# A change to a kernel

A Trainium2 kernel in raw Bass. Each change is traced through the code before it is run; then its result is given, and at the end why.

## The inputs

The reference program's inputs, by name, type and shape:

~~~text
L0_attn_x: float32 [4, 1024, 1024]
L0_attn_Wq: float32 [1024, 1024]
L0_attn_Wk: float32 [256, 1024]
L0_attn_Wv: float32 [256, 1024]
L0_attn_Wo: float32 [1024, 1024]
L0_ffn_in_gamma: float32 [1024]
L0_ffn_in_beta: float32 [1024]
L0_ffn_agg_w: float32 [1024, 1024]
L0_ffn_agg_b: float32 [1024]
L0_ffn_pn_gamma: float32 [1024]
L0_ffn_pn_beta: float32 [1024]
L0_ffn_d1_w: float32 [1024, 4096]
L0_ffn_d1_b: float32 [4096]
L0_ffn_d2_w: float32 [4096, 1024]
L0_ffn_d2_b: float32 [1024]
L0_ffn_bc_w: float32 [1024, 1024]
L0_ffn_bc_b: float32 [1024]
L0_ffn_gate_w: float32 [1024, 1024]
L0_ffn_gate_b: float32 [1024]
L0_ffn_out_gamma: float32 [1024]
L0_ffn_out_beta: float32 [1024]
~~~

## The kernel

This version passes the check below. Parts that the changes do not touch are left out, as marked.

~~~python
from contextlib import ExitStack
import concourse.bass as bass
from concourse import mybir
F32 = mybir.dt.float32
F32R = mybir.dt.float32r
ACT = mybir.ActivationFunctionType
ALU = mybir.AluOpType
AX = mybir.AxisListType
P = 128
B, T, C = 4, 1024, 1024
HEADS, KV, HS = 16, 4, 64
WINDOW, SINK = 512, 4
HID = 4096
KB = C // P
TB = T // P
HB = HID // P
BANK = 512
WB = WINDOW // P
WIDE = (WB + 1) * P
NEG = -3.0e38
SCALE = HS ** -0.5
EPS_X, EPS_FFN = 1e-5, 1e-6
Q_TILES, K_TILES, V_TILES, O_TILES = 8, 2, 2, 8
# ... lines 24 to 26 left out
GROUP = HEADS // KV
UNITS = KV * TB
PT_SLOTS = 8
COLS = 32
def start_counted(eng, *sems, dma=False):
    for s in sems:
        eng.sem_inc(s, 16 if dma else 1)
def after(n):
    return n + 1
def landed(n):
    return 16 * n + 16
def blocks_of(qb):
    return min(qb + 1, WB + 1)
class LayerNormStats:
    def __init__(self, stats_done, var_done, rstd_done, eps_added, wait_over):
        self.wait_over = wait_over
        self.stats_done, self.var_done = stats_done, var_done
        self.rstd_done, self.eps_added = rstd_done, eps_added
def ln_statistics(dve, ln, n, src, rows, st, mv):
    for half in range(2):
        last = dve.bn_stats(st[0:rows, half, :], src[:, half * BANK:(half + 1) * BANK])
    last.then_inc(ln.stats_done, 1)
    dve.wait_ge(ln.stats_done, n + 1)
    dve.sem_inc(ln.wait_over, 1)
    dve.bn_aggr(mv[0:rows, :], st[0:rows, :, :]).then_inc(ln.var_done, 1)
def ln_rstd(pool, ln, n, mv, rstd, rows, eps, minus_half):
    pool.wait_ge(ln.var_done, n + 1)
    pool.tensor_tensor(rstd[0:rows, 1:2], mv[0:rows, 1:2], eps[0:rows, :], ALU.add).then_inc(ln.eps_added, 1)
    pool.wait_ge(ln.eps_added, n + 1)
    pool.tensor_tensor(rstd[0:rows, 0:1], rstd[0:rows, 1:2], minus_half[0:rows, :],
                       ALU.pow).then_inc(ln.rstd_done, 1)
def ln_apply(dve, ln, n, dst, src, mv, rstd, rows):
    dve.wait_ge(ln.rstd_done, n + 1)
    return dve.tensor_scalar(dst, src, mv[0:rows, 0:1], rstd[0:rows, 0:1], ALU.subtract, ALU.mult)
def prepare_weights(nc, WT, Wq, Wk, Wv):
    SLOTS = 4
    with ExitStack() as ctx:
        def sb(name, shape, dt):
            return ctx.enter_context(nc.sbuf_tensor(name, shape, dt))
        def sem(name):
            return ctx.enter_context(nc.semaphore(name))
# ... lines 68 to 70 left out
        turned = [ctx.enter_context(nc.psum_tensor(f"w_turned{s}", [P, C], F32)) for s in range(SLOTS)]
# ... lines 72 to 75 left out
        def source(t):
            W, row = (Wq, t) if t < K0 else (Wk, t - K0) if t < V0 else (Wv, t - V0)
            return W[row * P:row * P + P, :]
        TURNS = O0 // SLOTS
        with nc.Block() as block:
            @block.sync
            def _(sp):
                for t in range(O0):
                    sp.wait_ge(lo_ready, t + 1)
                    sp.dma_start(WT[t, :, :], split[t % SLOTS][:, :, :].rearrange("p a n -> p (a n)").bitcast(F32)
                                 ).then_inc(split_stored[t % SLOTS], 16)
                for s in range(SLOTS):
                    sp.wait_ge(split_stored[s], 16 * TURNS)
            @block.gpsimd
            def _(pool):
                pool.memset(ident[:, :], 0.0).then_inc(zeroed, 1)
                pool.wait_ge(zeroed, 1)
                pool.affine_select(out=ident[:, :], in_=ident[:, :], compare_op=ALU.not_equal, fill=1.0,
                                   base=0, pattern=[[-1, P]], channel_multiplier=1).then_inc(ident_ready, 1)
            @block.tensor
            def _(pe):
                pe.wait_ge(ident_ready, 1)
                for t in range(O0):
                    s = t % SLOTS
                    pe.wait_ge(raw_loaded[s], 16 * (t // SLOTS) + 16)
                    if t >= SLOTS:
                        pe.wait_ge(lo_ready, t - SLOTS + 1)
                    for c in range(KB):
                        last = pe.transpose(turned[s][:, bass.ts(c, P)], raw[s][:, bass.ts(c, P)], ident[:, :])
                    last.then_inc(transposed, 1)
            @block.scalar
            def _(act):
                for t in range(SLOTS):
                    act.dma_start(raw[t][:, :], source(t)).then_inc(raw_loaded[t], 16)
                for t in range(O0):
                    s = t % SLOTS
                    act.wait_ge(transposed, t + 1)
                    if t >= SLOTS:
                        act.wait_ge(split_stored[s], 16 * (t // SLOTS))
                    act.activation(split[s][:, 0, :], turned[s][:, :], ACT.Copy).then_inc(hi_ready, 1)
                    if t + SLOTS < O0:
                        act.dma_start(raw[s][:, :], source(t + SLOTS)).then_inc(raw_loaded[s], 16)
            @block.vector
            def _(dve):
                for t in range(O0):
                    s = t % SLOTS
                    dve.wait_ge(hi_ready, t + 1)
                    dve.tensor_tensor(split[s][:, 1, :], turned[s][:, :], split[s][:, 0, :].bitcast(F32),
                                      ALU.subtract).then_inc(lo_ready, 1)
def unit_of(s):
    return s // TB, s % TB
def has_sink(qb):
    return qb > WB
def turns_of(qb):
    return blocks_of(qb) + has_sink(qb)
def turns_before(u):
    b, s = divmod(u, UNITS)
    whole = sum(turns_of(qb) for qb in range(TB))
    return (KV * b + s // TB) * whole + sum(turns_of(qb) for qb in range(s % TB))
def blocks_before(u):
    b, s = divmod(u, UNITS)
    whole = sum(blocks_of(qb) for qb in range(TB))
    return (KV * b + s // TB) * whole + sum(blocks_of(qb) for qb in range(s % TB))
def unit_with_block(m):
    whole = sum(blocks_of(qb) for qb in range(TB))
    u, left = TB * (m // whole), m % whole
    while left >= blocks_of(u % TB):
        left -= blocks_of(u % TB)
        u += 1
    return u
def attend(nc, WT, Y, BC, x, in_gamma, in_beta, agg_w, agg_b, pn_gamma, pn_beta, d1_w, d1_b, d2_w, d2_b,
           bc_w, bc_b):
    with ExitStack() as ctx:
        def sb(name, shape, dt=F32):
            return ctx.enter_context(nc.sbuf_tensor(name, shape, dt))
        def ps(name, cols):
            return ctx.enter_context(nc.psum_tensor(name, [P, cols], F32))
        def sem(name):
            return ctx.enter_context(nc.semaphore(name))
        WIDTH = WIDE + SINK
# ... lines 156 to 166 left out
        pt = sb("pt", [P, PT_SLOTS, GROUP, P])
# ... lines 168 to 183 left out
        pt_sink = [small_rows[96:96 + SINK, BANK * n:BANK * n + BANK].rearrange("p (h q) -> p h q", h=GROUP)
                   for n in range(2)]
# ... lines 186 to 192 left out
        s_ps = [ps(f"s_ps{n}", 2 * BANK) for n in range(2)]
        t_ps, o_ps, j_ps, f_ps = ps("t_ps", BANK), ps("o_ps", BANK), ps("j_ps", BANK), ps("f_ps", BANK)
        f_cols = f_ps[:, 0:KB * B]
        small_loaded, bias_loaded, last_loaded = sem("small_loaded"), sem("bias_loaded"), sem("last_loaded")
# ... lines 197 to 212 left out
        inv_ready, normed = sem("inv_ready"), sem("normed")
        turned, pt_ready, pv_done, y_ready = sem("turned"), sem("pt_ready"), sem("pv_done"), sem("y_ready")
        fw_used, rows_ready, f_turned = sem("fw_used"), sem("rows_ready"), sem("f_turned")
        t_rows_ready, cols_ready = sem("t_rows_ready"), sem("cols_ready")
# ... lines 217 to 219 left out
        AGG_TILES = 4
        D1_TILES, D2_TILES = 16, 16
        STEP_TILES = D1_TILES + D2_TILES
        BC0 = AGG_TILES + B * STEP_TILES
        FW_ALL = BC0 + AGG_TILES
        d1_view = d1_w.rearrange("(k p) (c n) -> c k p n", p=P, c=2)
        pairs_of = [m.rearrange("(k two p) n -> k p two n", two=2, p=P) for m in (agg_w, d2_w, bc_w)]
        def fw_source(n):
            if n < AGG_TILES:
                return pairs_of[0][n]
            if n >= BC0:
                return pairs_of[2][n - BC0]
            t = (n - AGG_TILES) % STEP_TILES
            if t < D1_TILES:
                return d1_view[t // KB, t % KB]
            return pairs_of[1][t - D1_TILES]
        D1_STEPS = (0, 1, 2, 2, 3, 4, 5, 6)
        TILES_AT = {s: [] for s in range(UNITS)}
# ... lines 238 to 242 left out
        HIDDEN_AT = {7: 0, 15: 1}
        STEPS = 3 * KB
        FILL = ((0, 14), (14, STEPS), (0, 14), (14, STEPS))
        def piece_at(s):
            half, part = divmod(s, 4)
            piece = 2 * half + 2 + part // 2
            return (piece, *FILL[part]) if piece < 4 * KV else None
        def piece_end(s):
            found = piece_at(s)
            return found[0] if found and found[2] == STEPS else None
        def piece_bank(piece):
            return o_ps if piece == 1 else j_ps
        Q_LNS, LNS = 2, TB + 1
        with nc.Block() as block:
            @block.sync
            def _(sp):
                def fw_load(n):
                    if n >= FW_ALL:
                        return
                    if n >= 2:
                        sp.wait_ge(fw_used, n - 1)
                    two = n < AGG_TILES or n >= BC0 or (n - AGG_TILES) % STEP_TILES >= D1_TILES
                    dst = fw[n % 2][:, :].rearrange("p (two n) -> p two n", two=2) if two else fw[n % 2][:, :]
                    sp.dma_start(dst, fw_source(n)).then_inc(fw_loaded[n % 2], 16)
                def v_weights(slot):
                    sp.dma_start(w[:, slot, :].bitcast(F32), WT[V0 + slot, :, :]).then_inc(vw_loaded, 16)
                def k_weights():
                    for m in range(K_TILES):
                        sp.dma_start(kw[:, m, :].bitcast(F32), WT[K0 + m, :, :]).then_inc(kw_loaded, 16)
                def q_weights(g, slot):
                    sp.dma_start(w[:, slot, :].bitcast(F32), WT[2 * g + slot, :, :]).then_inc(w_loaded[slot], 16)
                def store_y(b, s):
                    g, qb = unit_of(s)
                    u = UNITS * b + s
                    sp.wait_ge(y_ready, u + 1)
                    sp.dma_start(Y[TB * b + qb, :, 2 * g:2 * g + 2, :],
                                 y[u % 2][:, :].rearrange("p (k q) -> p k q", q=P)).then_inc(y_stored[u % 2], 16)
# ... lines 280 to 295 left out
                for b in range(B):
# ... lines 297 to 300 left out
                    for s in range(UNITS + 2):
                        if 1 <= s < UNITS + 1:
                            for _ in TILES_AT[s - 1]:
                                fw_load(n)
                                n += 1
                        if s % TB in (2, 4) and s < UNITS:
                            g, slot = s // TB, s % TB // 2 - 1
                            sp.wait_ge(q_full, 4 * KV * b + 4 * g + 2 + slot + 1)
                            if g + 1 < KV:
                                q_weights(g + 1, slot)
                            elif b + 1 < B:
                                v_weights(slot)
                        if s == UNITS and b + 1 < B:
                            sp.wait_ge(scores_ready, GROUP * UNITS * (b + 1))
                            k_weights()
# ... lines 316 to 328 left out
            def _(pool):
# ... lines 330 to 345 left out
                pool.wait_ge(masks_ready, 2)
                pool.memset(mask4[:, 0:SINK], 0.0).then_inc(masks_ready, 1)
                ln_rstd(pool, ln, 0, mv[0], rstd[0], B, eps_x, minus_half)
                ln_rstd(pool, ln, 1, mv[1], rstd[1], B, eps_ffn, minus_half)
                for b in range(B):
                    for t in range(TB):
                        if t >= 2:
                            pool.wait_ge(x_turned, TB * b + t - 1)
                        elif b:
                            pool.wait_ge(turned, turns_before(UNITS * b - 1))
                        pool.dma_start(xn[t % 2], x[b, bass.ts(t, P), :]).then_inc(x_loaded[t % 2], 16)
                        if t >= 1:
# ... lines 358 to 364 left out
                    if b:
                        pool.wait_ge(k_sink_ready, b)
                    pool.tensor_copy(v_sink, v[0:SINK, 0, :, :]).then_inc(v_sink_ready, 1)
                    pool.wait_ge(v_sink_ready, b + 1)
                    pool.wait_ge(k_lo_ready, 4 * b + 2)
                    for k in (k_hi, k_lo):
                        for block_no in range(WB + 1, TB):
                            last = pool.tensor_copy(k[:, :, block_no, P:P + SINK], k[:, :, 0, 0:SINK])
                    last.then_inc(k_sink_ready, 1)
            @block.scalar
            def _(act):
                def copy_rows(tiles):
                    act.wait_ge(fw_used, tiles)
                    act.activation(rows[:, :], f_ps[:, :], ACT.Copy).then_inc(rows_ready, 1)
                def x_high(b, t):
                    act.wait_ge(x_turned, TB * b + t + 1)
                    act.activation(x_hi[:, :, bass.ts(t, P)], s_ps[t % 2][:, :].rearrange("p (k n) -> p k n", n=P),
                                   ACT.Copy).then_inc(x_hi_ready, 1)
                def v_copy(b, t):
                    act.wait_ge(v_full, TB * b + t + 1)
                    act.activation(v[:, t, :, :], t_ps[:, 0:KV * HS].rearrange("p (g d) -> p g d", d=HS),
                                   ACT.Copy).then_inc(v_ready, 1)
                def k_copies(b, n):
                    m, ch = n % 2, n // 2
                    act.wait_ge(k_full, 4 * b + n + 1)
                    for head in range(2):
                        for half in range(2):
                            last = act.activation(k_hi[HS * half:HS * half + HS, 2 * m + head, 4 * ch:4 * ch + 4, 0:P],
                                                  (j_ps, o_ps)[m][HS * head:HS * head + HS, :]
                                                  .rearrange("p (k n) -> p k n", n=P), ACT.Copy)
                    last.then_inc(k_hi_ready, 1)
                def q_copies(b, piece):
                    pair, ch = piece % 2, piece // 2 % 2
                    act.wait_ge(q_full, 4 * KV * b + piece + 1)
                    for head in range(2):
                        h = slice(HS * head, HS * head + HS)
                        last = act.activation(q[h, 2 * pair + head, bass.ts(ch, BANK)], piece_bank(piece)[h, :], ACT.Copy)
                    last.then_inc(q_hi_ready, 1)
                def take_turned(b, s, i):
                    _, qb = unit_of(s)
                    u = UNITS * b + s
                    act.wait_ge(turned, turns_before(u) + i + 1)
                    if i < blocks_of(qb):
                        m = blocks_before(u) + i
                        if m >= PT_SLOTS:
                            act.wait_ge(pv_done, unit_with_block(m - PT_SLOTS) + 1)
                        dst, src = pt[:, m % PT_SLOTS, :, :], t_ps[:, :]
                    else:
                        if u >= 2:
                            act.wait_ge(pv_done, u - 1)
                        dst, src = pt_sink[u % 2], t_ps[0:SINK, :]
                    act.activation(dst, src.rearrange("p (h q) -> p h q", q=P), ACT.Copy).then_inc(pt_ready, 1)
                def exponentials(b, s, head):
                    _, qb = unit_of(s)
                    u = UNITS * b + s
                    width = blocks_of(qb) * P + (SINK if has_sink(qb) else 0)
                    slot = GROUP * (u % 2) + head
                    act.wait_ge(masked, GROUP * u + head + 1)
                    act.activation(probs[:, slot, 0:width], probs[:, slot, 0:width], ACT.Exp,
                                   bias=neg_max[:, slot:slot + 1], scale=-1.0,
                                   accum_out=row_sum[:, slot:slot + 1]).then_inc(exp_done, 1)
                def step(b, s):
                    n = turns_of(unit_of(s - 1)[1]) if s else 0
                    if s == 2 * TB:
                        act.wait_ge(hid_ready, 2 * b + 2)
                        act.activation(cols_view, h_pre[:, :, :], ACT.Gelu).then_inc(gelu_done, 1)
                    for i in range(6):
                        if i < n:
                            take_turned(b, s - 1, i)
                        if 1 <= i < 5 and s < UNITS:
                            exponentials(b, s, i - 1)
                        if i == 2 and s in HIDDEN_AT:
                            copy_rows(AGG_TILES + STEP_TILES * b + KB * HIDDEN_AT[s] + KB)
                    if piece_end(s) is not None and s < UNITS:
                        q_copies(b, piece_end(s))
                for b in range(B):
                    for t in range(TB + 1):
                        if t < TB and not (b and t < 2):
                            x_high(b, t)
                        if t >= 1:
                            v_copy(b, t - 1)
                        if t == 5:
                            k_copies(b, 0)
                            k_copies(b, 1)
                            if b == 0:
                                copy_rows(AGG_TILES)
                    k_copies(b, 2)
                    k_copies(b, 3)
                    q_copies(b, 0)
                    q_copies(b, 1)
                    for s in range(UNITS):
                        step(b, s)
                    for i in range(6):
                        take_turned(b, UNITS - 1, i)
                        if i < 2 and b + 1 < B:
                            x_high(b + 1, i)
                    copy_rows(AGG_TILES + STEP_TILES * (b + 1))
                copy_rows(FW_ALL)
            @block.tensor
            def _(pe):
                pe.wait_ge(ident_ready, 1)
                pe.wait_ge(fold_ready, 1)
                def turn_rows(n):
                    pe.wait_ge(t_rows_ready, n + 1)
                    for k in range(KB):
                        last = pe.matmul(f_cols[:, B * k:B * k + B], small_rows[0:64, bass.ts(k, P)],
                                         ident[0:64, COLS:COLS + B], start=True, stop=True)
                    last.then_inc(f_turned, 1)
                def ffn_tile(n, first, start, stop):
                    pe.wait_ge(fw_loaded[n % 2], 16 * (n // 2) + 16)
                    for j in range(4):
                        last = pe.matmul(f_ps[COLS * j:COLS * j + COLS, :], cols[:, B * first[j]:B * first[j] + COLS],
                                         fw[n % 2][:, bass.ts(j, BANK)], start=start, stop=stop)
                    last.then_inc(fw_used, 1)
                def square_tile(n, k, tiles):
                    ffn_tile(n, (2 * k, 2 * k, 2 * k + 1, 2 * k + 1), k == 0, k == tiles - 1)
                def fold_rows(n):
                    pe.wait_ge(rows_ready, n + 1)
                    for ch in range(2):
                        last = pe.matmul(f_ps[COLS * ch:COLS * ch + B, :], fold[:, ch, :], rows[:, :], start=True, stop=True)
                    last.then_inc(folded, 1)
                def turn(b, t):
                    pe.wait_ge(xn_ready, TB * b + t + 1)
                    if t >= 2:
                        pe.wait_ge(x_lo_ready, TB * b + t - 1)
                    elif b:
                        pe.wait_ge(masked, GROUP * UNITS * b)
                    for c in range(KB):
                        last = pe.transpose(s_ps[t % 2][:, bass.ts(c, P)], xn[t % 2][:, bass.ts(c, P)], ident[:, :])
                    last.then_inc(x_turned, 1)
                def v_proj(b, t):
                    pe.wait_ge(x_lo_ready, TB * b + t + 1)
                    if t == 0:
                        pe.wait_ge(vw_loaded, 32 * b + 32)
                        if b:
                            pe.wait_ge(pt_ready, turns_before(UNITS * b))
                    else:
                        pe.wait_ge(v_ready, TB * b + t)
                    for c in range(KB):
                        for xs, wp in ((x_hi, 0), (x_hi, 1), (x_lo, 0)):
                            last = pe.matmul(t_ps[:, 0:KV * HS], xs[:, c, bass.ts(t, P)],
                                             w[:, :, wp * C + c * P:wp * C + c * P + P],
                                             start=(c == 0 and xs is x_hi and wp == 0), stop=(c == KB - 1 and xs is x_lo))
                    last.then_inc(v_full, 1)
                def proj(out, weights, ch, a, z):
                    for i in range(a, z):
                        c, m = divmod(i, 3)
                        wp, xs = ((0, x_hi), (0, x_lo), (1, x_hi))[m]
                        last = pe.matmul(out[:, :], weights[:, wp * C + c * P:wp * C + c * P + P],
                                         xs[:, c, bass.ts(ch, BANK)], start=i == 0, stop=i == STEPS - 1)
                    return last
                def k_proj(b, n):
                    m, ch = n % 2, n // 2
                    if n == 0:
                        pe.wait_ge(kw_loaded, 32 * b + 32)
                        if b:
                            pe.wait_ge(y_ready, UNITS * b)
                    if n == 2:
                        pe.wait_ge(x_lo_ready, TB * b + TB)
                    if n >= 2:
                        pe.wait_ge(k_lo_ready, 4 * b + n - 1)
                    proj((j_ps, o_ps)[m], kw[:, m, :], ch, 0, STEPS).then_inc(k_full, 1)
                def q_proj(b, piece, a, z):
                    g, ch, pair = piece // 4, piece // 2 % 2, piece % 2
                    if a == 0:
                        if ch == 0:
                            pe.wait_ge(w_loaded[pair], 16 * (KV * b + g) + 16)
                        if piece < 2:
                            pe.wait_ge(k_lo_ready, 4 * b + 3 + piece)
                        else:
                            pe.wait_ge(q_lo_ready, 4 * KV * b + piece)
                    last = proj(piece_bank(piece), w[:, pair, :], ch, a, z)
                    if z == STEPS:
                        last.then_inc(q_full, 1)
                def scores(b, s, head):
                    g, qb = unit_of(s)
                    u = UNITS * b + s
                    n = blocks_of(qb)
                    if s % 4 == 0 and head % 2 == 0:
                        pe.wait_ge(q_lo_ready, 4 * KV * b + 2 * (s // 4) + head // 2 + 1)
                    if s == 0 and head == 0:
                        pe.wait_ge(k_lo_ready, 4 * b + 4)
                    if s == WB + 1 and head == 0:
                        pe.wait_ge(k_sink_ready, b + 1)
                    if s or head >= 2:
# ... lines 550 to 554 left out
                    if n > WB:
                        pieces.append((BANK, slice(qb, qb + 1), P + (SINK if has_sink(qb) else 0)))
                    for o, blocks, keys in pieces:
                        width = (blocks.stop - blocks.start) * keys
# ... lines 559 to 562 left out
                def turn_probs(b, s, i):
                    _, qb = unit_of(s)
                    u = UNITS * b + s
                    if i == 0:
                        pe.wait_ge(normed, GROUP * u + GROUP)
                    if turns_before(u) + i:
                        pe.wait_ge(pt_ready, turns_before(u) + i)
                    elif s == 0:
                        pe.wait_ge(v_ready, TB * b + TB)
                    rows_ = P if i < blocks_of(qb) else SINK
                    for head in range(GROUP):
                        last = pe.transpose(t_ps[0:rows_, bass.ts(head, P)],
                                            probs[:, GROUP * (u % 2) + head, P * i:P * i + rows_], ident[:, :])
                    last.then_inc(turned, 1)
                def values(b, s):
                    g, qb = unit_of(s)
                    u = UNITS * b + s
                    n = blocks_of(qb)
                    if s == 0:
                        pe.wait_ge(v_ready, TB * b + TB)
                    if u:
                        pe.wait_ge(y_ready, u)
                    if s == WB + 1:
                        pe.wait_ge(v_sink_ready, b + 1)
                    for i in range(turns_of(qb)):
                        pe.wait_ge(pt_ready, turns_before(u) + i + 1)
                        if i < n:
                            lhs, rhs = v[:, qb - n + 1 + i, g, :], pt[:, (blocks_before(u) + i) % PT_SLOTS, :, :]
                        else:
                            lhs, rhs = v_sink[:, g, :], pt_sink[u % 2]
                        for half in range(2):
                            last = pe.matmul(o_ps[HS * half:HS * half + HS, 0:2 * P], lhs, rhs[:, half::2, :],
                                             start=i == 0, stop=i == turns_of(qb) - 1)
                    last.then_inc(pv_done, 1)
                def turn_hidden(b, half):
                    pe.wait_ge(rows_ready, 1 + 3 * b + half + 1)
                    spread = ident[:, :].rearrange("p (j n) -> p j n", n=COLS)[:, :, 0:B]
                    for i in range(4):
                        last = pe.matmul(f_ps[:, 4 * B * i:4 * B * i + 4 * B], rows[:, bass.ts(i, P)], spread,
                                         start=True, stop=True)
                    last.then_inc(hid_turned, 1)
                def ffn_step(b, t):
                    n = AGG_TILES + STEP_TILES * b + t
                    if t < D1_TILES:
# ... lines 607 to 611 left out
                        ffn_tile(n, (k, k, k, k), k == 0, k == KB - 1)
                    else:
                        if t == D1_TILES:
                            pe.wait_ge(gelu_done, b + 1)
                        square_tile(n, t - D1_TILES, D2_TILES)
                def step(b, s):
                    turns = turns_of(unit_of(s - 1)[1]) if s else 0
                    fill = piece_at(s)
                    a, z = fill[1:] if fill else (0, 0)
                    early = a > 0
                    for i in range(max(turns, GROUP)):
                        if i < turns:
                            turn_probs(b, s - 1, i)
                        if i < GROUP:
                            scores(b, s, i)
                        if a < z and (early or i >= 2):
                            more = min(z, a + (3 if early else 2))
                            q_proj(b, fill[0], a, more)
                            a = more
                    if s in HIDDEN_AT:
                        turn_hidden(b, HIDDEN_AT[s])
                    if a < z:
                        q_proj(b, fill[0], a, z)
                    for t in TILES_AT[s]:
                        ffn_step(b, t)
                    if s:
                        values(b, s - 1)
                turn_rows(0)
                for b in range(B):
                    for t in range(TB + 1):
                        if t < TB and not (b and t < 2):
                            turn(b, t)
                        if t >= 1:
                            v_proj(b, t - 1)
                        if b == 0 and 1 <= t < 1 + AGG_TILES:
                            if t == 1:
                                pe.wait_ge(cols_ready, 1)
# ... lines 649 to 661 left out
                    for i in range(6):
                        turn_probs(b, UNITS - 1, i)
                        if i < 2 and b + 1 < B:
                            turn(b + 1, i)
                    values(b, UNITS - 1)
# ... lines 667 to 673 left out
            def _(dve):
# ... lines 675 to 679 left out
                def scale_cols(gamma, n):
                    dve.wait_ge(f_turned, n + 1)
                    for k in range(KB):
                        last = dve.tensor_scalar(cols_view[:, k, :], f_cols[:, B * k:B * k + B],
                                                 affine[:, gamma, k:k + 1], affine[:, gamma + 1, k:k + 1],
                                                 ALU.mult, ALU.add)
                    last.then_inc(cols_ready, 1)
                def add_rows(n, dst, carry):
                    dve.wait_ge(folded, n + 1)
                    for ch in range(2):
                        part = bass.ts(ch, BANK)
                        out = dst[:, part] if carry is None else rows[COLS * ch:COLS * ch + B, :]
                        last = dve.tensor_tensor(out, f_ps[COLS * ch:COLS * ch + B, :], bias_rows[:, part], ALU.add)
                        if carry is None:
                            last.then_inc(thought_ready, 1)
                    if carry is not None:
                        last.then_inc(biased, 1)
                        dve.wait_ge(biased, n)
                        for ch in range(2):
                            part = bass.ts(ch, BANK)
                            dve.tensor_tensor(dst[:, part], carry[:, part], rows[COLS * ch:COLS * ch + B, :],
                                              ALU.add).then_inc(thought_ready, 1)
                def stats(b, t):
                    dve.wait_ge(x_loaded[t % 2], 16 * (4 * b + t // 2) + 16)
                    ln_statistics(dve, ln, Q_LNS + LNS * b + t, xn[t % 2], P, st[t % 2], mv[t % 2])
                def normalise(b, t):
                    ln_apply(dve, ln, Q_LNS + LNS * b + t, xn[t % 2], xn[t % 2], mv[t % 2], rstd[t % 2], P
                             ).then_inc(xn_ready, 1)
                def x_low(b, t):
                    dve.wait_ge(x_hi_ready, TB * b + t + 1)
                    dve.tensor_tensor(x_lo[:, :, bass.ts(t, P)], s_ps[t % 2][:, :].rearrange("p (k n) -> p k n", n=P),
                                      x_hi[:, :, bass.ts(t, P)].bitcast(F32), ALU.subtract).then_inc(x_lo_ready, 1)
                def k_low(b, n):
                    m, ch = n % 2, n // 2
                    dve.wait_ge(k_hi_ready, 4 * b + n + 1)
                    for head in range(2):
                        h = slice(HS * head, HS * head + HS)
                        for half in range(2):
                            last = dve.tensor_tensor(
                                k_lo[HS * half:HS * half + HS, 2 * m + head, 4 * ch:4 * ch + 4, 0:P],
                                (j_ps, o_ps)[m][h, :].rearrange("p (k n) -> p k n", n=P),
                                k_hi[h, 2 * m + head, 4 * ch:4 * ch + 4, 0:P].bitcast(F32), ALU.subtract)
                    last.then_inc(k_lo_ready, 1)
                def q_low(b, piece):
                    pair, ch = piece % 2, piece // 2 % 2
                    dve.wait_ge(q_hi_ready, 4 * KV * b + piece + 1)
                    for head in range(2):
                        hi = slice(HS * head, HS * head + HS)
                        lo = slice(HS * (1 - head), HS * (1 - head) + HS)
                        last = dve.tensor_tensor(q[lo, 2 * pair + head, bass.ts(ch, BANK)], piece_bank(piece)[hi, :],
                                                 q[hi, 2 * pair + head, bass.ts(ch, BANK)].bitcast(F32), ALU.subtract)
                    last.then_inc(q_lo_ready, 1)
                def mask_scores(b, s, head):
                    _, qb = unit_of(s)
                    u = UNITS * b + s
                    n = blocks_of(qb) * P
                    width = n + (SINK if has_sink(qb) else 0)
                    m = mask4[:, 0:n] if qb == WB else mask[:, WIDE - n:WIDE - n + width]
                    slot = GROUP * (u % 2) + head
                    if u == 0 and head == 0:
                        dve.wait_ge(masks_ready, 3)
                    dve.wait_ge(scores_ready, GROUP * u + head + 1)
                    dve.tensor_tensor_reduce(out=probs[:, slot, 0:width], in0=s_ps[head % 2][:, 0:width], in1=m,
                                             scale=-SCALE, scalar=-NEG, op0=ALU.add, op1=ALU.min,
                                             accum_out=neg_max[:, slot:slot + 1]).then_inc(masked, 1)
                def invert(b, s, pair):
                    u = UNITS * b + s
                    part = slice(GROUP * (u % 2) + 2 * pair, GROUP * (u % 2) + 2 * pair + 2)
                    dve.wait_ge(exp_done, GROUP * u + 2 * pair + 2)
                    dve.reciprocal(inv_sum[:, part], row_sum[:, part]).then_inc(inv_ready, 1)
                def divide(b, s, head):
                    _, qb = unit_of(s)
                    u = UNITS * b + s
                    width = blocks_of(qb) * P + (SINK if has_sink(qb) else 0)
                    slot = GROUP * (u % 2) + head
                    if head % 2 == 0:
                        dve.wait_ge(inv_ready, 2 * u + head // 2 + 1)
                    dve.tensor_scalar(probs[:, slot, 0:width], probs[:, slot, 0:width], inv_sum[:, slot:slot + 1], None,
                                      ALU.mult).then_inc(normed, 1)
                def take_y(b, s):
                    u = UNITS * b + s
                    dve.wait_ge(pv_done, u + 1)
                    if u >= 2:
                        dve.wait_ge(y_stored[u % 2], 16 * (u // 2))
                    dve.tensor_copy(y[u % 2][:, :], o_ps[:, 0:2 * P]).then_inc(y_ready, 1)
                def add_hidden(b, half):
                    n = 16 * half
                    dve.wait_ge(hid_turned, 2 * b + half + 1)
                    if b == 0 and half == 0:
                        dve.wait_ge(bias_spread, 1)
                    dve.tensor_tensor(h_pre[:, n:n + 16, :].rearrange("p (j i) r -> p j i r", i=4),
                                      f_ps[:, 0:16 * B].rearrange("p (i j r) -> p j i r", j=4, r=B),
                                      d1_bias_rows[:, n:n + 16, :].rearrange("p (j i) r -> p j i r", i=4),
                                      ALU.add).then_inc(hid_ready, 1)
                def think(b):
                    n = Q_LNS + LNS * b + TB
                    dve.wait_ge(thought_ready, 2 + 2 * b)
                    ln_statistics(dve, ln, n, thought, B, st[0], mv[0])
                def step(b, s):
                    if s >= 2:
                        take_y(b, s - 2)
                    mask_scores(b, s, 0)
                    mask_scores(b, s, 1)
                    mask_scores(b, s, 2)
                    invert(b, s, 0)
                    divide(b, s, 0)
                    mask_scores(b, s, 3)
                    divide(b, s, 1)
                    invert(b, s, 1)
                    if s in HIDDEN_AT:
                        add_hidden(b, HIDDEN_AT[s])
                    divide(b, s, 2)
                    divide(b, s, 3)
                    if piece_end(s) is not None:
                        q_low(b, piece_end(s))
                dve.wait_ge(last_loaded, 16)
                ln_statistics(dve, ln, 0, thought, B, st[0], mv[0])
                ln_apply(dve, ln, 0, thought, thought, mv[0], rstd[0], B).then_inc(last_normed, 1)
                dve.wait_ge(last_normed, 1)
                ln_statistics(dve, ln, 1, thought, B, st[1], mv[1])
                ln_apply(dve, ln, 1, t_rows, thought, mv[1], rstd[1], B).then_inc(t_rows_ready, 1)
                dve.wait_ge(small_loaded, 16 * 5)
                for row in range(B):
                    last = dve.tensor_copy(d1_bias_rows[:, :, row], d1_bias[:, :])
                last.then_inc(bias_spread, 1)
                dve.wait_ge(filled, 1)
                scale_cols(0, 0)
                stats(0, 0)
                for b in range(B):
                    for t in range(TB + 1):
                        if t < TB and not (b and t < 2):
                            normalise(b, t)
                        if t >= 1:
                            x_low(b, t - 1)
                        if t + 1 < TB and not (b and t < 1):
                            stats(b, t + 1)
                        if t == 6:
                            k_low(b, 0)
                            k_low(b, 1)
                        if t == 7:
                            if b == 0:
                                dve.wait_ge(bias_loaded, 16)
                                add_rows(0, thought, None)
                            think(b)
                        if t == TB:
                            ln_apply(dve, ln, Q_LNS + LNS * b + TB, t_rows, thought, mv[0], rstd[0], B
                                     ).then_inc(t_rows_ready, 1)
                    k_low(b, 2)
                    scale_cols(2, 1 + b)
                    k_low(b, 3)
                    q_low(b, 0)
                    q_low(b, 1)
                    for s in range(UNITS):
                        step(b, s)
                    take_y(b, UNITS - 2)
                    if b + 1 < B:
                        stats(b + 1, 0)
                        normalise(b + 1, 0)
                        stats(b + 1, 1)
                        normalise(b + 1, 1)
                    take_y(b, UNITS - 1)
                    if b == 0:
                        dve.wait_ge(bias_loaded, 32)
                    add_rows(1 + b, thought, thought)
                dve.wait_ge(thought_ready, 2 + 2 * B)
                dve.tensor_copy(t_rows, thought).then_inc(t_rows_ready, 1)
                dve.wait_ge(f_turned, 2 + B)
                dve.tensor_copy(cols_view[:, 0:KB, :], f_cols.rearrange("p (k b) -> p k b", b=B)).then_inc(cols_ready, 1)
                dve.wait_ge(bias_loaded, 48)
                add_rows(1 + B, t_rows, None)
def finish(nc, Wo, Y, BC, x, gate_w, gate_b, out_gamma, out_beta, out):
    TILES = B * TB
    with ExitStack() as ctx:
        def sb(name, shape, dt=F32):
            return ctx.enter_context(nc.sbuf_tensor(name, shape, dt))
        def ps(name):
            return ctx.enter_context(nc.psum_tensor(name, [P, C], F32))
        def sem(name):
            return ctx.enter_context(nc.semaphore(name))
        wo = sb("wo", [P, O_TILES, 2, KB, P], F32R)
        g_hi, g_lo = sb("g_hi", [P, KB, C], F32R), sb("g_lo", [P, KB, C], F32R)
        gate_bias, gamma, beta, bc = (sb(n, [P, C]) for n in ("gate_bias", "gamma", "beta", "bc"))
        xt = [sb(f"b_x{s}", [P, C]) for s in range(2)]
        xn = [sb(f"b_xn{s}", [P, C]) for s in range(2)]
        yt = [sb(f"b_y{s}", [P, C]) for s in range(2)]
        x_hi, x_lo = ([sb(f"{n}{s}", [P, KB, P], F32R) for s in range(2)] for n in ("bx_hi", "bx_lo"))
        y_hi, y_lo = sb("by_hi", [P, KB, P], F32R), sb("by_lo", [P, KB, P], F32R)
        a, res = sb("b_a", [P, C]), sb("b_res", [P, C])
        ident = sb("b_ident", [P, P])
        eps_x, eps_ffn, minus_half = sb("b_eps_x", [P, 1]), sb("b_eps_ffn", [P, 1]), sb("b_minus_half", [P, 1])
        st = [sb(f"b_st{s}", [P, 2, 6]) for s in range(2)]
        mv = [sb(f"b_mv{s}", [P, 2]) for s in range(2)]
        rstd = [sb(f"b_rstd{s}", [P, 2]) for s in range(2)]
        x_ps, gate_ps, out_ps = ps("x_ps"), ps("gate_ps"), ps("out_ps")
        raw = [yt[1], a, res, xn[1], gamma, beta]
        RAW = len(raw)
        raw_loaded = [sem(f"b_raw_loaded{s}") for s in range(RAW)]
        vec_loaded = sem("b_vec_loaded")
        bc_loaded = sem("b_bc_loaded")
        x_loaded = [sem(f"b_x_loaded{s}") for s in range(2)]
        y_loaded = [sem(f"b_y_loaded{s}") for s in range(2)]
        stored = sem("b_stored")
        filled, ident_ready, w_hi_ready, w_lo_ready = (sem("b_filled"), sem("b_ident_ready"), sem("b_w_hi"),
                                                       sem("b_w_lo"))
        wo_turned = sem("b_wo_turned")
        ln = LayerNormStats(sem("b_ln_stats"), sem("b_ln_var"), sem("b_ln_rstd"), sem("b_ln_eps"), sem("b_ln_wait_over"))
        xn_ready, turned = sem("b_xn_ready"), sem("b_turned")
        x_hi_ready, x_lo_ready, y_hi_ready, y_lo_ready = sem("bx_hi"), sem("bx_lo"), sem("by_hi"), sem("by_lo")
        gate_done, out_done = sem("b_gate_done"), sem("b_out_done")
# ... lines 889 to 891 left out
        WEIGHTS = 2 * KB
        def post_no(t):
            return 2 * t + 2 if follows(t, 1) else 2 * TILES - 1
        def wo_flat(n, part):
            return wo[:, n, part, :, :].rearrange("p k m -> p (k m)")
        def wo_ps(n):
            return (gate_ps, out_ps)[n % 2]
# ... lines 899 to 902 left out
        GROUP = TB // 2
        def tiles(eng, body, start=None):
            with eng.Fori(0, TILES // GROUP - 1) as i:
                if start:
                    start(i)
                for s in range(GROUP):
                    body(GROUP * i + s, s % 2, 2 * i + s // 2, i if s == 0 else None)
            if start:
                start(TILES // GROUP - 1)
            for s in range(GROUP):
                body(TILES - GROUP + s, s % 2, (TILES - GROUP + s) // 2, TILES // GROUP - 1 if s == 0 else None)
        def follows(t, n):
            return not isinstance(t, int) or t + n < TILES
        with nc.Block() as block:
            @block.sync
            def _(sp):
# ... lines 919 to 922 left out
                for n in range(WEIGHTS):
                    if n >= RAW:
                        sp.wait_ge(w_lo_ready, n - RAW + 1)
                    src = (gate_w, Wo)[n % 2]
                    sp.dma_start(raw[n % RAW][:, :], src[bass.ts(n // 2, P), :]).then_inc(raw_loaded[n % RAW], 16)
                sp.wait_ge(w_lo_ready, WEIGHTS)
                sp.dma_start(yt[1][:, :], y_rows[bass.ts(1, P), :]).then_inc(y_loaded[1], 16)
                for dst, vec in ((gate_bias, gate_b), (gamma, out_gamma), (beta, out_beta)):
                    sp.dma_start(dst[:, :], vec.partition_broadcast(P)).then_inc(vec_loaded, 16)
                def load_bc(group):
                    if not isinstance(group, int) or group:
                        sp.wait_ge(mixed, after(GROUP * group))
                    sp.dma_start(bc[:, :], bc_rows[bass.ds(group, 1), :].rearrange("a c -> (a c)")
                                 .partition_broadcast(P)).then_inc(bc_loaded, 16)
                def body(t, s, pair, group):
                    if follows(t, 2):
                        sp.wait_ge(y_lo_ready, after(t + 1))
                        sp.dma_start(yt[s][:, :], y_rows[bass.ds(P * (t + 2), P), :]).then_inc(y_loaded[s], 16)
                    sp.wait_ge(res_ready, after(t + 1))
                    if follows(t, 2):
                        sp.dma_start(xt[s][:, :], x_flat[bass.ds(P * (t + 2), P), :]).then_inc(x_loaded[s], 16)
                    sp.dma_start(out_flat[bass.ts(t, P), :], res[:, :]).then_inc(stored, 16)
# ... lines 945 to 956 left out
                def body(t, s, pair, group):
                    if follows(t, 1):
                        ln_rstd(pool, ln, post_no(t) - 1, mv[1 - s], rstd[1 - s], P, eps_x, minus_half)
                    ln_rstd(pool, ln, post_no(t), mv[s], rstd[s], P, eps_ffn, minus_half)
                tiles(pool, body)
            @block.scalar
            def _(act):
                for n in range(WEIGHTS):
                    if n % 2 == 0:
                        act.wait_ge(raw_loaded[n % RAW], 16 * (n // RAW) + 16)
                        act.activation(g_hi[:, n // 2, :], raw[n % RAW][:, :], ACT.Copy).then_inc(w_hi_ready, 1)
                    else:
                        act.wait_ge(wo_turned, n // 2 + 1)
                        act.activation(wo_flat(n // 2, 0), wo_ps(n // 2)[:, :], ACT.Copy).then_inc(w_hi_ready, 1)
                def hi_part(dst, src, ready):
                    act.activation(dst[:, :, :].rearrange("p k n -> p (k n)"), src[:, :], ACT.Copy).then_inc(ready, 1)
                act.wait_ge(turned, 1)
                hi_part(x_hi[0], x_ps, x_hi_ready)
                act.wait_ge(y_loaded[0], 16)
                hi_part(y_hi, yt[0], y_hi_ready)
                def body(t, s, pair, group):
                    act.wait_ge(z_ready, t + 1)
                    act.activation(a[:, :], a[:, :], ACT.Sigmoid).then_inc(sig_ready, 1)
                    if follows(t, 1):
                        act.wait_ge(turned, t + 2)
                        hi_part(x_hi[1 - s], x_ps, x_hi_ready)
                    act.wait_ge(shifted, t + 1)
# ... lines 984 to 991 left out
            def _(pe):
                pe.wait_ge(ident_ready, 1)
                def turn(t, s):
                    pe.wait_ge(xn_ready, t + 1)
                    for c in range(KB):
                        last = pe.transpose(x_ps[:, bass.ts(c, P)], xn[s][:, bass.ts(c, P)], ident[:, :])
                    last.then_inc(turned, 1)
                def products(out_, hi, lo, w_hi, w_lo, blocks=range(KB)):
                    for c in blocks:
                        for lhs, rhs in ((hi, w_hi), (hi, w_lo), (lo, w_hi)):
                            for half in range(2):
                                last = pe.matmul(out_[:, bass.ts(half, BANK)], lhs[:, c, :], rhs(c, half),
                                                 start=(c == 0 and lhs is hi and rhs is w_hi),
                                                 stop=(c == KB - 1 and lhs is lo))
                    return last
                def gate_part(part):
                    return lambda c, half: part[:, c, bass.ts(half, BANK)]
                def wo_part(part):
                    return lambda c, half: wo[:, 4 * half:4 * half + 4, part, c, :]
# ... lines 1011 to 1021 left out
                def body(t, s, pair, group):
                    pe.wait_ge(x_lo_ready, t + 1)
                    products(gate_ps, x_hi[s], x_lo[s], parts[0], parts[1]).then_inc(gate_done, 1)
                    pe.wait_ge(gated, after(t))
                    pe.wait_ge(y_lo_ready, after(t + 1))
                    products(out_ps, y_hi, y_lo, parts[2], parts[3], range(KB // 2))
                    if follows(t, 1):
                        turn(t + 1, 1 - s)
                    products(out_ps, y_hi, y_lo, parts[2], parts[3], range(KB // 2, KB)).then_inc(out_done, 1)
                tiles(pe, body)
            @block.vector
            def _(dve):
                start_counted(dve, res_ready, gated, y_lo_ready, mixed)
                def apply_input(n, s):
                    ln_apply(dve, ln, n, xn[s][:, :], xt[s][:, :], mv[s], rstd[s], P).then_inc(xn_ready, 1)
# ... lines 1037 to 1039 left out
                for n in range(WEIGHTS):
                    dve.wait_ge(w_hi_ready, n + 1)
                    if n % 2 == 0:
                        dst, src, hi = g_lo[:, n // 2, :], raw[n % RAW][:, :], g_hi[:, n // 2, :]
                    else:
                        dst, src, hi = wo_flat(n // 2, 1), wo_ps(n // 2)[:, :], wo_flat(n // 2, 0)
                    dve.tensor_tensor(dst, src, hi.bitcast(F32), ALU.subtract).then_inc(w_lo_ready, 1)
                def lo_part(dst, src, hi, hi_ready, n, ready):
                    dve.wait_ge(hi_ready, n)
                    dve.tensor_tensor(dst[:, :, :].rearrange("p k n -> p (k n)"), src[:, :],
                                      hi[:, :, :].rearrange("p k n -> p (k n)").bitcast(F32),
                                      ALU.subtract).then_inc(ready, 1)
# ... lines 1052 to 1089 left out
def program(nc, x, Wq, Wk, Wv, Wo, in_gamma, in_beta, agg_w, agg_b, pn_gamma, pn_beta, d1_w, d1_b, d2_w, d2_b,
            bc_w, bc_b, gate_w, gate_b, out_gamma, out_beta, out):
    WT = nc.dram_tensor("WT", (O0, P, 2 * C), F32, kind="Internal").ap()
    Y = nc.dram_tensor("Y", (B * TB, P, KB, P), F32, kind="Internal").ap()
    BC = nc.dram_tensor("BC", (B, 2, C), F32, kind="Internal").ap()
    prepare_weights(nc, WT, Wq, Wk, Wv)
    attend(nc, WT, Y, BC, x, in_gamma, in_beta, agg_w, agg_b, pn_gamma, pn_beta, d1_w, d1_b, d2_w, d2_b,
           bc_w, bc_b)
    finish(nc, Wo, Y, BC, x, gate_w, gate_b, out_gamma, out_beta, out)
_INS = ["L0_attn_x", "L0_attn_Wq", "L0_attn_Wk", "L0_attn_Wv", "L0_attn_Wo", "L0_ffn_in_gamma", "L0_ffn_in_beta",
# ... lines 1100 to 1102 left out
_OUTS = [((4, 1024, 1024), "float32")]
def kernel(**inputs):
# ... lines 1105 to 1110 left out
    for name in _INS:
        a = _np.ascontiguousarray(inputs[name])
        arrays[f"in_{name}_dram"] = a
        args.append(nc.dram_tensor(f"in_{name}_dram", a.shape, _mybir.dt.from_np(a.dtype), kind="ExternalInput").ap())
    for i, (shape, dtype) in enumerate(_OUTS):
        dt = _mybir.dt.from_np(_np.dtype(dtype))
        args.append(nc.dram_tensor(f"out_{i}_dram", shape, dt, kind="ExternalOutput").ap())
# ... lines 1118 to 1122 left out
~~~

## The check

Each version is built for the chip and then run in the instruction-level simulator with its race detector on. The run must end, and the outputs must be finite and agree with the reference within bounds. A version can fail by a data race, a semaphore race, a deadlock, NaN or inf, wrong values, a read of memory that it has not written, or a refusal by the build. The simulator fills memory that was never written with NaN and refuses most reads of bytes that still belong to an earlier tile. The race detector takes semaphore waits and drains, with what follows from them, as order. Queue order serves between TensorE's matmuls and transposes, except in the row-tile case below; on another engine it does not order a compute instruction's write after an earlier compute instruction's read, whatever the distance. It also counts as data races, when nothing orders them, two engines on one PSUM bank and 32-partition quadrant, reads included; two matmuls from different row tiles of one tiling mode into one bank and quadrant; and two Pool instructions in which different Q7 cores both read or both write the same 16 partitions, the cores being counted from each operand's start partition. A wait on an engine's compute instruction covers its earlier compute instructions. Most reads of SBUF or PSUM bytes last written under another tensor's name are refused, padding included.

## Change 1, to the kernel above

~~~diff
--- before.py
+++ after.py
@@ -429,7 +429,7 @@
                         act.wait_ge(hid_ready, 2 * b + 2)
                         act.activation(cols_view, h_pre[:, :, :], ACT.Gelu).then_inc(gelu_done, 1)
                     for i in range(6):
-                        if i < n:
+                        if i < n and i % 2 == 0:
                             take_turned(b, s - 1, i)
                         if 1 <= i < 5 and s < UNITS:
                             exponentials(b, s, i - 1)
@@ -455,7 +455,8 @@
                     for s in range(UNITS):
                         step(b, s)
                     for i in range(6):
-                        take_turned(b, UNITS - 1, i)
+                        if i % 2 == 0:
+                            take_turned(b, UNITS - 1, i)
                         if i < 2 and b + 1 < B:
                             x_high(b + 1, i)
                     copy_rows(AGG_TILES + STEP_TILES * (b + 1))
@@ -762,6 +763,20 @@
                     if u >= 2:
                         dve.wait_ge(y_stored[u % 2], 16 * (u // 2))
                     dve.tensor_copy(y[u % 2][:, :], o_ps[:, 0:2 * P]).then_inc(y_ready, 1)
+                def take_turned(b, s, i):
+                    _, qb = unit_of(s)
+                    u = UNITS * b + s
+                    dve.wait_ge(turned, turns_before(u) + i + 1)
+                    if i < blocks_of(qb):
+                        m = blocks_before(u) + i
+                        if m >= PT_SLOTS:
+                            dve.wait_ge(pv_done, unit_with_block(m - PT_SLOTS) + 1)
+                        dst, src = pt[:, m % PT_SLOTS, :, :], t_ps[:, :]
+                    else:
+                        if u >= 2:
+                            dve.wait_ge(pv_done, u - 1)
+                        dst, src = pt_sink[u % 2], t_ps[0:SINK, :]
+                    dve.tensor_copy(dst, src.rearrange("p (h q) -> p h q", q=P)).then_inc(pt_ready, 1)
                 def add_hidden(b, half):
                     n = 16 * half
                     dve.wait_ge(hid_turned, 2 * b + half + 1)
@@ -778,12 +793,19 @@
                 def step(b, s):
                     if s >= 2:
                         take_y(b, s - 2)
+                    n = turns_of(unit_of(s - 1)[1]) if s else 0
                     mask_scores(b, s, 0)
+                    if n > 1:
+                        take_turned(b, s - 1, 1)
                     mask_scores(b, s, 1)
                     mask_scores(b, s, 2)
+                    if n > 3:
+                        take_turned(b, s - 1, 3)
                     invert(b, s, 0)
                     divide(b, s, 0)
                     mask_scores(b, s, 3)
+                    if n > 5:
+                        take_turned(b, s - 1, 5)
                     divide(b, s, 1)
                     invert(b, s, 1)
                     if s in HIDDEN_AT:
@@ -832,6 +854,8 @@
                     for s in range(UNITS):
                         step(b, s)
                     take_y(b, UNITS - 2)
+                    for i in (1, 3, 5):
+                        take_turned(b, UNITS - 1, i)
                     if b + 1 < B:
                         stats(b + 1, 0)
                         normalise(b + 1, 0)
~~~

### Trace

1. The diff, hunk by hunk.
- ACT `step`: `take_turned(b, s - 1, i)` now runs only for even i. It touches `t_ps`, `pt`, `pt_sink`, `turned`, `pv_done` and `pt_ready`.
- ACT batch tail: `take_turned(b, UNITS - 1, i)` runs only for even i. `x_high(b + 1, i)` stays for i < 2.
- DVE: a new `take_turned` has the same waits and indices, uses `tensor_copy`, and increments `pt_ready`.
- DVE `step`: turn 1 comes after `mask_scores` 0, turn 3 after `mask_scores` 2, and turn 5 after `mask_scores` 3.
- DVE batch tail: turns 1, 3, 5 of unit 31 are placed after `take_y(b, UNITS - 2)` and before `stats(b + 1, 0)` and `normalise(b + 1, 0)`.

2. Coverage of the turns. `turns_of(qb)` for qb 0 to 7 gives 1, 2, 3, 4, 5, 6, 6, 6, a total of 33. ACT takes 0, 2, 4 and DVE takes 1, 3, 5 under `n > 1`, `n > 3`, `n > 5`. At n = 2, DVE takes 1; at n = 5, ACT takes 0, 2, 4 and DVE takes 1, 3; at n = 6, all six are taken. Unit 31 has qb 7 and six turns, so the unconditional tail loops match. No turn is lost or taken twice.

3. Can two engines incrementing `pt_ready` make its waits ambiguous? PE issues turn i only after `pe.wait_ge(pt_ready, turns_before(u) + i)`, and the copier of turn i waits `turned >= turns_before(u) + i + 1`. Copy i therefore precedes turn i+1, which precedes copy i+1. The N-th increment always comes from the same copy. The same chain keeps ACT, DVE and PE apart on the `t_ps` bank, which the Trainium skill's PSUM page demands for any two engines on one bank and quadrant. This closes.

4. Overwriting `pt`. For unit u, block m goes to slot m % 8, and the wait is on `pv_done` for the unit holding block m - 8. With five blocks per unit, i = 3 gives a block of the previous unit, so `pv_done >= u`. In step s (taking unit s - 1), DVE has already passed `take_y(b, s - 2)`, which waits for that same value. PE issued `values(b, s - 2)` in step s - 1. The wait is met, and since `values` itself waited on `pt_ready`, the earlier writer is ordered too. For `pt_sink[u % 2]`, `pv_done >= u - 1` covers unit u - 2. Operands: DVE reads one PSUM input, fp32, and writes SBUF, with shapes of 128 by 4 by 128 or 4 by 4 by 128. The skill allows a VectorE read of PSUM.

5. Does the order inside `step` close a cycle? At s = 8, unit 7 has six turns.
- PE: turn 0, scores 0, turn 1, scores 1, turn 2, scores 2, turn 3, scores 3, turn 4, turn 5. Turn 1 needs ACT copy 0, which is first in ACT's step.
- DVE: mask 0 needs scores 0, and copy 1 needs turn 1. Copy 1 frees turn 2. Mask 1 and mask 2 need scores 1 and 2.
- ACT: exponential 0 needs mask 0, copy 2 needs turn 2, and exponential 1 needs mask 1.
- DVE copy 3 needs turn 3, which needs ACT copy 2. Neither waits on anything later on DVE.
- ACT exponential 2 needs mask 2, and copy 4 needs turn 4, which needs DVE copy 3. DVE invert 0 needs exponentials 0 and 1. Mask 3 needs scores 3. DVE copy 5 needs turn 5, which needs ACT copy 4, placed ahead of exponential 3.

The printed `q_proj` waits name `q_lo_ready` values produced at the end of earlier DVE steps. Part of the `scores` waits is left out (lines 550 to 554) and is not guessed at. The printed lines give no cycle here.

6. First trip: s = 0 has n = 0, so DVE copies nothing. s = 1 has n = 1, so only ACT copies. At s = 2, unit 1 has two turns. `turns_before(1)` = 1, so DVE waits `turned >= 3`. PE turn 1 of that unit waits `pt_ready >= 2`, from ACT copy 0. This closes.

7. The batch tail at b = 0, unit 31. `turns_before(31)` = 3 * 33 + 27 = 126. PE runs:
`turn_probs(b, UNITS - 1, i)` and then `if i < 2 and b + 1 < B: turn(b + 1, i)`.
At i = 0, `turn_probs` raises `turned` to 127. Next comes `turn(1, 0)`, whose first line is `pe.wait_ge(xn_ready, TB * b + t + 1)`, here `xn_ready >= 9`. Batch 0 has given eight increments, one per `normalise(0, t)`, so the ninth must come from `normalise(1, 0)`.

8. Who gives that ninth increment, and when? DVE now runs `take_y(b, UNITS - 2)`, then `take_turned(b, UNITS - 1, 1)`, and only later `stats(b + 1, 0)` and `normalise(b + 1, 0)`. The new call waits `dve.wait_ge(turned, turns_before(u) + i + 1)` = 126 + 2 = 128. The 128th increment comes from `turn_probs(0, 31, 1)`, which PE reaches only after `turn(1, 0)`. PE waits at `xn_ready >= 9`, and DVE waits at `turned >= 128`.

9. Could another party break the circle? `turned` is incremented in this block only by `last.then_inc(turned, 1)` in `turn_probs`, on PE. `xn_ready` is incremented only by `normalise`, on DVE. ACT takes turn 0, raises `pt_ready` to 127, and then sits in `x_high(1, 0)` waiting `x_turned >= 9`, which also needs `turn(1, 0)`. Pool loads `xn[0]` once `turned >= 126`, which holds, but neither waiting engine is released by that alone. The waits stand ahead of the needed instructions in each engine's stream, and the skill's PE reordering concerns only LDWEIGHTS, not passing a semaphore wait. The circle is closed on every schedule.

10. The earlier form of the tail had no DVE wait on unit 31's turns before `normalise(1, 0)`. PE could pass `turn(1, 0)` while ACT took the turns in order. The new placement is what ties the two together.

11. Weighing. Steps 3 to 6 leave no race or bad value met earlier in batch 0. Step 8 is certain, at the end of batch 0, since B = 4 makes `b + 1 < B` true. The forecast is a deadlock between PE at `turn(1, 0)` and DVE at `take_turned(0, 31, 1)`, with ACT stuck behind them.

Verdict before the run: it deadlocks (chance of passing: 2 in 100).

### Result

The version deadlocked.

~~~text
DeadlockException: Deadlock detected!
simulate(): machine quiescent with 9 timeline(s) still parked — deadlock:
  Core 0: DVE waits for PE, PE waits for DVE.
  The program has branches, so an instruction said to be still to come may never run.
  Core 0: DVE is stuck at I-15182 (EventSemaphore, just before kernel.py:779): turned (Sem155) is 127 and must be >= 128. PE I-6170 (Matmult, kernel.py:575) would add 1, but comes 12 instructions after I-6157, where PE is stuck; 400 more instructions would add to it.
  Core 0: PE is stuck at I-6157 (EventSemaphore, just before kernel.py:494): xn_ready (Sem136) is 8 and must be >= 9. DVE I-15197 (TensorScalarPtr, kernel.py:60) would add 1, but comes 10 instructions after I-15182, where DVE is stuck; 23 more instructions would add to it.
  Core 0: ACT is stuck at I-1789 (Activation, kernel.py:381): x_turned (Sem137) is 8 and must be >= 9. PE I-6165 (Matmult, kernel.py:494) would add 1, but comes 8 instructions after I-6157, where PE is stuck; 23 more instructions would add to it.
  Core 0: SP is stuck at I-470 (DMACopy, kernel.py:278): y_ready (Sem158) is 31 and must be >= 32. DVE I-15208 (TensorCopy, kernel.py:765) would add 1, but comes 17 instructions after I-15182, where DVE is stuck; 96 more instructions would add to it.
  Core 0: PL is stuck at I-1030 (TensorTensor, kernel.py:54): ln_var (
~~~

## Trying a fix

Trace steps 7 to 9 found it. DVE's line, `turned` at 127 needing 128, is step 8's wait in `take_turned(0, 31, 1)`. PE's, `xn_ready` at 8 needing 9, is step 7's `turn(1, 0)`. Both `normalise` calls must precede the tail copies, since `turn(1, 1)` precedes turn 2.

~~~diff
--- before.py
+++ after.py
@@ -855,6 +855,4 @@
                         step(b, s)
                     take_y(b, UNITS - 2)
-                    for i in (1, 3, 5):
-                        take_turned(b, UNITS - 1, i)
                     if b + 1 < B:
                         stats(b + 1, 0)
@@ -862,4 +860,6 @@
                         stats(b + 1, 1)
                         normalise(b + 1, 1)
+                    for i in (1, 3, 5):
+                        take_turned(b, UNITS - 1, i)
                     take_y(b, UNITS - 1)
                     if b == 0:
~~~

`normalise(1, 0)` and `normalise(1, 1)` again need nothing from unit 31 beyond turn 0, so PE passes both `turn` calls, and copies 1 to 5 alternate between DVE and ACT before `take_y(b, UNITS - 1)`. All 132 turns per batch are still counted. The chain through `pt_ready` and `turned` orders both engines on `t_ps`. The remaining risk is an alias in the left-out allocations, or a later-batch wait hidden by this deadlock; both look small. Chance of passing: 92 in 100.

The patched version passed the check.

The passing run bears out the new order and leaves no second fault showing; it was not run on a chip. The patch cures the fault and keeps all the split copies. "Both `normalise` calls must precede the tail copies" is false: `turn(1, 1)` follows turn 1, so only `normalise(1, 0)` must precede copy 1. `normalise(1, 1)` must precede copy 3, because turn 3 comes after `turn(1, 1)` on PE; the patch also puts it ahead of copy 1, which the cure does not need. "Nothing from unit 31 beyond turn 0" rests partly on left-out Pool lines.

## Why change 1 failed

The deciding rule comes from the code: each engine's stream holds at a wait, and here each missing increment lies behind the other engine's wait. Before the change, DVE reached both `normalise` calls of the next batch with no wait on unit 31's turns in front of them.

The Trainium skill's page on debugging hangs lists unsatisfiable semaphore waits as a cause of hangs, so a chip would likely hang too (not run).

The trace in hindsight. The forecast before the run was right, by the true cause; step 8 decided it. Step 9's ACT wait is confirmed as well. The sum 27 for seven units (1+2+3+4+5+6+6) and 3 * 33 + 27 = 126 recount correctly.

Step 5 rested partly on left-out lines of `scores`; the passing run of the patched version settles that doubt for this check. Step 3's ordering of `pt_ready` is supported by the same run, since the patched version keeps the split copies.

To carry over. When work moves to another engine, compare each new wait, those in loop tails included, with the partner engine's interleaving at that point: a wait for turn i must not stand ahead of an instruction that the partner needs before it can issue turn i.
